# A change to a kernel

A Trainium2 kernel in raw Bass. Each change is traced through the code before it is run; then its result is given, and at the end why.

## The inputs

From the reference program:

~~~python
kernel_name = 'mk_conv_preact_d2_conv_nchw8_71512b'
_drawn_inputs = setup_inputs
def setup_inputs(seed: int = 0):
    np.random.seed(seed)
    _w = jnp.asarray
    def _rec_inputs():
        import jax
        import jax.numpy as jnp
        _gk = jax.random.key(seed)
        x = -9.629e-05 + 1 * jax.random.normal(jax.random.fold_in(_gk, 1), (8, 8, 1024, 1024), jnp.float32)
        return x
    x = _rec_inputs()
    def _L0_conv_setup():
        import jax, jax.numpy as jnp
        import numpy as np
        import math
        B, C_IN, C_OUT = (32, 8, 8)
        H, W = (1024, 1024)
        KH, KW = (3, 3)
        STRIDE = 1
        PAD = 1
        key = jax.random.key(seed)
        k1, k2, k3 = jax.random.split(key, 3)
        stdv = math.sqrt(1.0 / (C_IN * KH * KW))
        x = jax.random.normal(k1, (B, C_IN, H, W), dtype=jnp.float32)
        weight = jax.random.uniform(k2, (C_OUT, C_IN, KH, KW), dtype=jnp.float32, minval=-stdv, maxval=stdv)
        bias = jax.random.uniform(k3, (C_OUT,), dtype=jnp.float32, minval=-stdv, maxval=stdv)
        return {'input': x, 'weight': weight, 'bias': bias}
    _L0_conv_all = _L0_conv_setup()
    _L0_conv_in = {k: v for k, v in _L0_conv_all.items() if k in ('weight', 'bias', )}
    del _L0_conv_all
    def _L1_conv_setup():
        import jax, jax.numpy as jnp
        import numpy as np
        key = jax.random.key(seed)
        k1, k2, k3 = jax.random.split(key, 3)
        x = jax.random.normal(k1, (16, 8, 1024, 1024), dtype=jnp.float32)
        weight = jax.random.normal(k2, (8, 8, 3, 3), dtype=jnp.float32) * 0.1
        bias = jax.random.normal(k3, (8,), dtype=jnp.float32) * 0.1
        return {'x': x, 'weight': weight, 'bias': bias}
    _L1_conv_all = _L1_conv_setup()
    _L1_conv_in = {k: v for k, v in _L1_conv_all.items() if k in ('weight', 'bias', )}
    del _L1_conv_all
    return {
        "x": x,
        "L0_conv_weight": _L0_conv_in["weight"],
        "L0_conv_bias": _L0_conv_in["bias"],
        "L1_conv_weight": _L1_conv_in["weight"],
        "L1_conv_bias": _L1_conv_in["bias"],
    }
def setup_inputs(seed=0):
    import zlib
    import numpy as np
    out = dict(_drawn_inputs(seed))
    spreads = {}
    factors = {}
    for name, (base, spread) in spreads.items():
        noise = np.random.default_rng([zlib.crc32(name.encode()), seed]).standard_normal(out[name].shape)
        drawn = base * np.exp(spread * noise) if base else spread * noise
        out[name] = jnp.asarray(drawn.astype(out[name].dtype))
    for name, factor in factors.items():
        out[name] = (out[name] * factor).astype(out[name].dtype)
    return out
~~~

## The kernel

This version passes the check below. Lines that stand in the diff are not repeated here, as marked.

~~~python
from contextlib import ExitStack
import concourse.bass as bass
from concourse import mybir
F32 = mybir.dt.float32
ALU = mybir.AluOpType
ACT = mybir.ActivationFunctionType
AX_X = mybir.AxisListType.X
P = 128
CH = 8
IMAGES = 8
SIDE = 1024
GROUPS = 4
GROUP_CH = CH // GROUPS
GROUP_SIZE = GROUP_CH * SIDE * SIDE
EPS = 1e-5
BANK = 512
KW = 3
ROWS = P // CH
HALF = P // 2
TILE = P // 4
BLOCKS = SIDE // ROWS
UNITS = BLOCKS // 2
TRIP = 4
TRIPS = UNITS // TRIP
SLOTS = 2 * TRIP
LAST_SLOT = SLOTS - 1
PASSES = 2 * IMAGES
MAIN, ABOVE = range(2)
QUARTERS = P // TILE
HALVES = SIDE // BANK
RING = 4
EVICTS = 3
FREE = 6
STAT_ROWS = 256
# ... lines 35 to 42 stand in the diff
MEETS = (((0, 0, 2, 0), (1, 1, 3, 0), (2, 2, 3, 0), (3, 3, 3, 0)), ((2, 0, 0, 2), (3, 0, 1, 1)))
BANDS = 2 * QUARTERS * sum(len(m) for m in MEETS)
def stat_at(g):
    return [i for i in range(STATS) if STAT_UNITS[i] == g]
# ... lines 47 to 53 stand in the diff
        def sb(name, shape, dt=F32):
            return ctx.enter_context(nc.sbuf_tensor(name, shape, dt))
        def sem(name):
            return ctx.enter_context(nc.semaphore(name))
        x_tile = sb("x_tile", [P, SLOTS, SIDE + 2])
        out_tile = sb("out_tile", [P, RING, 2, SIDE])
        stat_tile = sb("stat_tile", [P, STAT_SLOTS, STAT_PARTS * BANK])
        head = sb("head", [P, SIDE])
        pad_row = sb("pad_row", [P, SIDE])
        zeros = sb("zeros", [P, SIDE])
# ... lines 64 to 102 stand in the diff
        stat_loaded = [sem(f"stat_loaded{s}") for s in range(STAT_SLOTS)]
        stat_used = sem("stat_used")
        unit_begun, results_seen = sem("unit_begun"), sem("results_seen")
# ... lines 106 to 116 stand in the diff
        def units_through(n, g):
            return 2 * UNITS * n + (g + 1)
        def blocks_through(n, g):
            return 16 * (2 * TRIPS * n + (g // TRIP + 1))
        def stores_before(n, g):
            return 32 * (2 * UNITS // RING * n + g // RING)
        def evicts_through(n, g, parts):
            return EVICTS * 2 * UNITS * n + (EVICTS * g + parts + FREE)
        block = ctx.enter_context(nc.Block())
        @block.sync
        def _(sp):
            def load_stat(n, i, used):
                s = i % STAT_SLOTS
                if used is not None:
# ... lines 131 to 138 stand in the diff
                               2 * UNITS * n + 1)
                    sp.sem_inc(rows_wanted)
                    load_stat(n + 1, i, STATS * n + (STATS + i + 1 - STAT_SLOTS))
            for i in range(STAT_SLOTS):
                load_stat(0, i, None)
            for i in range(STAT_SLOTS, STATS):
                load_stat(0, i, i + 1 - STAT_SLOTS)
            with sp.Fori(0, IMAGES - 1) as n:
                image(n)
            for s in range(RING):
# ... lines 149 to 158 stand in the diff
                made[0] += 1
                instruction.then_inc(constants, 1)
                pool.wait_ge(constants, made[0])
            pool.wait_ge(constants, 1)
# ... lines 163 to 180 stand in the diff
                if layer == 0:
                    to = mid[bass.ds(n, 1), CH * row:CH * (row + ROWS), :].rearrange("n a w -> (n a) w")
                else:
                    to = out_by_row[row:row + ROWS, bass.ds(n, 1)].rearrange("r n c w -> r (n c) w")
                pool.wait_ge(evicted, evicts_through(n, g, EVICTS if i else 1))
                pool.sem_inc(results_seen)
                pool.dma_start(to, out_tile[:, g % RING, i]).then_inc(stored[g % RING], 16)
# ... lines 188 to 194 stand in the diff
                    for i in range(2):
                        store(n, g, i)
        @block.scalar
# ... lines 198 to 203 stand in the diff
                r, lo, hi, tap = met
                act.dma_start(band[start + CH * r:start + CH * (r + 1), layer, kind, :,
                                   CH * lo:CH * (hi + 1)],
                              taps[layer, :, :, CH * tap:CH * (tap + hi - lo + 1)]) \
                   .then_inc(setup_loaded, 16)
            for layer in range(2):
                for q in range(QUARTERS):
                    for kind in (MAIN, ABOVE):
                        for met in MEETS[kind]:
                            load_taps(layer, kind, TILE * q, met)
            def rows_of(layer, n, first, rows):
                if layer == 0:
                    return x_by_row[first:first + rows, bass.ds(n, 1)].rearrange("r n c w -> r (n c) w")
                return mid[bass.ds(n, 1), CH * first:CH * (first + rows), :] \
                    .rearrange("n a w -> (n a) w")
            def load_block(layer, n, b):
                first = ROWS * b + 1
                rows = ROWS - 1 if b == BLOCKS - 1 else ROWS
                act.dma_start(x_tile[0:CH * rows, b % SLOTS, 1:SIDE + 1],
                             rows_of(layer, n, first, rows)).then_inc(rows_loaded[b % SLOTS], 16)
            def load_head(layer, n):
                act.dma_start(head[P - CH:P, :], rows_of(layer, n, 0, 1)).then_inc(head_loaded, 16)
            def load_last_pad(layer, n):
                act.wait_ge(pad_row_filled, 2 * n + (layer + 1))
                act.sem_inc(rows_asked)
                act.dma_start(x_tile[P - CH:P, LAST_SLOT, 1:SIDE + 1], pad_row[0:CH, :]) \
                    .then_inc(last_pad_loaded, 16)
            def load_next(n, g, last_image):
                layer, u = divmod(g, UNITS)
                if g == UNITS:
                    for s in range(RING):
                        act.wait_ge(stored[s], stores_before(n, UNITS + s))
                        act.sem_inc(rows_asked)
                if g == UNITS - TRIP:
                    for s in range(RING):
                        act.wait_ge(stored[s], stores_before(n, UNITS - TRIP - RING + s))
                        act.sem_inc(rows_asked)
                if layer == 1 and u == 0 and not last_image:
                    load_head(0, n + 1)
                if layer == 0 and u == RING:
                    act.wait_ge(stored[0], stores_before(n, RING))
                    act.sem_inc(rows_asked)
                    load_head(1, n)
                def load(to, of):
                    at = g + to
                    if at // UNITS < 2:
                        load_block(at // UNITS, n, 2 * (at % UNITS) + of)
                    elif not last_image:
                        load_block(0, n + 1, 2 * (at % UNITS) + of)
                if (g + TRIP - 1) % UNITS == UNITS - 1:
                    load_last_pad(layer, n)
                    load(TRIP, 0)
                    act.wait_ge(last_pad_loaded, 32 * n + 16 * (layer + 1))
                    act.sem_inc(rows_asked)
                    load(TRIP - 1, 1)
                else:
                    load(TRIP - 1, 1)
                    load(TRIP, 0)
            def evict(n, g, first_image, last_image):
                layer, u = divmod(g, UNITS)
                slot, parity = g % RING, g % 2
                act.wait_ge(conv_done, units_through(n, g))
                if g >= RING or not first_image:
                    act.wait_ge(stored[slot], stores_before(n, g))
                if layer == 0 and u >= RING:
                    act.wait_ge(mid_taken, UNITS * n + (u - RING + 1))
                if layer == 1 and u < RING:
# ... lines 271 to 286 stand in the diff
            for b in range(LAST_SLOT):
                load_block(0, 0, b)
            image(0, first_image=True)
            with act.Fori(1, IMAGES - 1) as n:
                image(n)
            image(IMAGES - 1, last_image=True)
        @block.tensor
        def _(pe):
            def sums(p):
# ... lines 296 to 317 stand in the diff
            def columns_of(parity, i, quarter, c):
                column = TILE * ((quarter + 2 * i) % 4)
                return conv[column:column + TILE, parity, i, c * BANK:(c + 1) * BANK]
            def add(parity, j, c, kw):
                first, end = c == 0 and kw == 0, c == 1 and kw == KW - 1
                for i in range(2):
                    slot = 2 * j + i
                    for q in range(QUARTERS):
                        part = slice(TILE * q, TILE * (q + 1))
                        nc.tensor.matmul(columns_of(parity, i, q, c), wts[part, MAIN, kw],
                                         rows_of(TILE * q, TILE, slot, c, kw), start=first, stop=end)
                    for q in range(QUARTERS):
                        above = (q - 1) % QUARTERS
                        part = slice(TILE * above, TILE * (above + 1))
                        last = nc.tensor.matmul(columns_of(parity, i, q, 1 - c), wts[part, ABOVE, kw],
                                                rows_of(TILE * above, TILE,
                                                        slot if q else (slot - 1) % SLOTS, 1 - c, kw),
                                                start=first, stop=end)
                return last
            def convolve(p, t, j):
                parity = j % 2
                for i in range(2):
                    pe.wait_ge(rows_loaded[2 * j + i], 16 * (TRIPS * p + t) + 16)
                pe.wait_ge(evicted, EVICTS * (UNITS * p + TRIP * t) + (EVICTS * (j - 1) + FREE))
                pe.sem_inc(unit_begun)
                for kw in range(KW):
                    last = add(parity, j, 0, kw)
                last.then_inc(half_added, 1)
                pe.wait_ge(half_added, UNITS * p + TRIP * t + (j + 1))
                pe.sem_inc(unit_begun)
                for kw in range(KW):
                    last = add(parity, j, 1, kw)
                last.then_inc(conv_done, 1)
            pe.wait_ge(setup_loaded, SETUP)
            pe.wait_ge(constants, CONSTANTS)
            with pe.Fori(0, PASSES) as p:
                sums(p)
                pe.wait_ge(pads_written, p + 1)
                pe.wait_ge(wts_ready, p + 1)
                pe.sem_inc(unit_begun)
                with pe.Fori(0, TRIPS) as t:
                    for j in range(TRIP):
# ... lines 360 to 366 stand in the diff
                return instruction.then_inc(chain, 1)
            def wait_for_all():
                dve.wait_ge(chain, begun[0] + steps[0])
            def take_x(n, i, turn):
                s = i % STAT_SLOTS
                dve.wait_ge(stat_loaded[s], 16 * (n * (STATS // STAT_SLOTS) + turn))
                for q in range(STAT_PARTS):
                    last = dve.bn_stats(bn_x[:, i * STAT_PARTS + q, :],
                                        stat_tile[:, s, q * BANK:(q + 1) * BANK])
                last.then_inc(stat_used, 1)
            def take_mid(n, u):
                for i in range(2):
                    dve.wait_ge(evicted, evicts_through(n, u, EVICTS if i else 1))
                    for h in range(HALVES):
# ... lines 381 to 487 stand in the diff
            wait_for_all()
# ... lines 489 to 495 stand in the diff
                        last = dve.bn_stats(
                            bn_x[:, bass.ds(k * (STAT_SLOTS * STAT_PARTS) + (s * STAT_PARTS + q), 1), :]
                            .rearrange("p a b -> p (a b)"),
# ... lines 499 to 504 stand in the diff
            image(IMAGES - 1, True)
def _taps(weight, np):
    return np.transpose(np.asarray(weight)[:, :, ::-1, :], (1, 3, 2, 0)).reshape(CH, KW, -1)
def _group_sums(np):
    channel, row = np.arange(P) % CH, np.arange(P) // CH
    same = (channel[:, None] // GROUP_CH) == (channel[None, :] // GROUP_CH)
    inner = (row >= 1) & (row <= ROWS - 2)
    parts = (same / (ROWS * GROUP_CH), same * inner[:, None] / GROUP_SIZE,
             same * (row == 0)[:, None] / GROUP_SIZE,
             same * (row == ROWS - 1)[:, None] / GROUP_SIZE)
    return np.ascontiguousarray(np.stack(parts, axis=1), dtype=np.float32)
def kernel(x, L0_conv_weight, L0_conv_bias, L1_conv_weight, L1_conv_bias):
    import numpy as np
    import concourse.bacc as bacc
    from concourse.bass_utils import run_bass_kernel_spmd
    biases = np.stack([np.asarray(L0_conv_bias), np.asarray(L1_conv_bias)], axis=1)
    arrays = {
        "x_dram": np.ascontiguousarray(x),
        "taps_dram": np.ascontiguousarray(np.stack([_taps(L0_conv_weight, np),
                                                    _taps(L1_conv_weight, np)])),
        "bias_dram": np.ascontiguousarray(np.tile(biases, (ROWS, 1))),
        "group_sums_dram": _group_sums(np),
    }
    nc = bacc.Bacc("TRN2", target_bir_lowering=False, num_devices=1)
    args = [nc.dram_tensor(name, a.shape, mybir.dt.from_np(a.dtype), kind="ExternalInput").ap()
            for name, a in arrays.items()]
    out = nc.dram_tensor("out_dram", (IMAGES, CH, SIDE, SIDE), F32, kind="ExternalOutput").ap()
    conv_preact_blocks(nc, *args, out)
    result = run_bass_kernel_spmd(nc, [arrays], core_ids=[0])
    return result.results[0]["out_dram"]
~~~

## The check

Each version is built for the chip and then run in the instruction-level simulator with its race detector on. The run must end, and the outputs must be finite and agree with the reference within bounds. A version can fail by a data race, a semaphore race, a deadlock, NaN or inf, wrong values, a read of memory that it has not written, or a refusal by the build. The simulator fills memory that was never written with NaN and refuses most reads of bytes that still belong to an earlier tile.

## Change 1, to the kernel above

~~~diff
--- before.py
+++ after.py
@@ -35,8 +35,13 @@
 STATS = CH * SIDE // STAT_ROWS
 STAT_SLOTS = 4
 STAT_PARTS = STAT_ROWS * SIDE // P // BANK
-PER_GROUP = STATS * STAT_PARTS // GROUPS
-MID_PARTS = UNITS * 2 * HALVES
+STAT_PAIRS = STAT_ROWS // CH // 2
+PARTS = UNITS * 2 * HALVES
+LATE = 2
+LATE_PARTS = LATE * 2 * HALVES
+SPLIT_AT = (0, PARTS - LATE_PARTS, PARTS)
+SHARES = (1 - LATE / UNITS, LATE / UNITS)
+assert STATS * STAT_PARTS == PARTS and STAT_PARTS == 2 * HALVES
 STAT_UNITS = sorted(list(range(0, 60, 2)) + [31, 33])
 STAT_AHEAD = 2
 assert len(STAT_UNITS) == STATS
@@ -47,7 +52,7 @@
 def conv_preact_blocks(nc: bass.Bass, x: bass.AP, taps: bass.AP, bias_in: bass.AP,
                        group_sums: bass.AP, out: bass.AP):
     mid = nc.dram_tensor("mid_dram", (IMAGES, SIDE * CH, SIDE), F32).ap()
-    x_rows = x.rearrange("n c h w -> (n c h) w")
+    x_by_pair = x.rearrange("n c (h a) w -> h n c (a w)", a=2)
     x_by_row = x.rearrange("n c h w -> h n c w")
     out_by_row = out.rearrange("n c h w -> h n c w")
     with ExitStack() as ctx:
@@ -64,39 +69,38 @@
         one = sb("one", [P, TILE])
         ones = sb("ones", [P, SLOTS, 2])
         band = sb("band", [P, 2, 2, KW, TILE])
-        ident = sb("ident", [P, 2, TILE])
+        ident = sb("ident", [P, 2, KW, TILE])
         is_first = sb("is_first", [P, 1])
         is_above = sb("is_above", [P, 1])
+        of_layer = sb("of_layer", [P, 2])
         same_group = sb("same_group", [P, P])
+        sum_parts = sb("sum_parts", [P, 2, P])
+        taps_in = sb("taps_in", [P, KW * KW * CH])
+        tap_sum = sb("tap_sum", [P, CH])
+        sum_taps = sb("sum_taps", [P, P])
         bias_col = sb("bias_col", [P, 2])
-        own_group = sb("own_group", [P, GROUPS])
-        mid_group = sb("mid_group", [P, GROUPS])
-        average = sb("average", [P, P])
         wts = sb("wts", [P, 2, KW, TILE])
-        plain = sb("plain", [P, 2, KW, TILE])
         bias = sb("bias", [P, 1])
-        bn_x = sb("bn_x", [P, STATS * STAT_PARTS, 6])
-        bn_mid = sb("bn_mid", [P, MID_PARTS, 6])
-        mv_x = sb("mv_x", [P, GROUPS, 2])
-        mv_mid = sb("mv_mid", [P, 2])
-        share = sb("share", [P, GROUPS])
-        mean = sb("mean", [P, GROUPS])
-        shift = sb("shift", [P, GROUPS])
-        var = sb("var", [P, GROUPS])
-        root = sb("root", [P, GROUPS])
-        rstd = sb("rstd", [P, GROUPS])
-        newton = sb("newton", [P, GROUPS])
-        picked = sb("picked", [P, 2, GROUPS])
+        bn_x = sb("bn_x", [P, PARTS, 6])
+        bn_mid = sb("bn_mid", [P, PARTS, 6])
+        mv = sb("mv", [P, 2, 2])
+        shift = sb("shift", [P, 2])
+        share = sb("share", [P, 2])
+        var = sb("var", [P, 1])
+        root = sb("root", [P, 1])
+        rstd = sb("rstd", [P, 1])
+        newton = sb("newton", [P, 1])
         own_mean = sb("own_mean", [P, 1])
         own_rstd = sb("own_rstd", [P, 1])
         taken = sb("taken", [P, 1])
         above = sb("above", [P, 1])
         conv = ctx.enter_context(nc.psum_tensor("conv", [P, 2, 2, SIDE], F32))
         setup_loaded = sem("setup_loaded")
-        SETUP = 16 * (BANDS + 2)
+        SETUP = 16 * (BANDS + 4)
         bands_zeroed = sem("bands_zeroed")
         constants = sem("constants")
-        CONSTANTS = 1 + 2 * QUARTERS + 2 + 2
+        CONSTANTS = 1 + 2 * QUARTERS + 2 + 2 + 2 + 2 * ROWS
+        tap_sums = sem("tap_sums")
         rows_loaded = [sem(f"rows_loaded{s}") for s in range(SLOTS)]
         head_loaded, last_pad_loaded = sem("head_loaded"), sem("last_pad_loaded")
         stored = [sem(f"stored{s}") for s in range(RING)]
@@ -106,11 +110,12 @@
         sums_begun = sem("sums_begun")
         rows_wanted, rows_asked = sem("rows_wanted"), sem("rows_asked")
         half_added, conv_done = sem("half_added"), sem("conv_done")
+        second_taken = sem("second_taken")
         evicted, mid_taken = sem("evicted"), sem("mid_taken")
         mean_share, mean_summed = sem("mean_share"), sem("mean_summed")
         var_share, var_summed, var_read = sem("var_share"), sem("var_summed"), sem("var_read")
         root_done = sem("root_done")
-        mean_known, pad_row_filled = sem("mean_known"), sem("pad_row_filled")
+        mean_known, above_known, pad_row_filled = sem("mean_known"), sem("above_known"), sem("pad_row_filled")
         taken_known, bias_summed = sem("taken_known"), sem("bias_summed")
         pads_written, wts_ready = sem("pads_written"), sem("wts_ready")
         chain = sem("chain")
@@ -131,8 +136,8 @@
                     sp.wait_ge(stat_used, used)
                     sp.sem_inc(rows_wanted)
                 sp.dma_start(stat_tile[:, s],
-                             x_rows[bass.ds((n * STATS + i) * STAT_ROWS, STAT_ROWS), :]
-                             .rearrange("(p a) w -> p (a w)", p=P)).then_inc(stat_loaded[s], 16)
+                             x_by_pair[STAT_PAIRS * i:STAT_PAIRS * (i + 1), bass.ds(n, 1)]
+                             .rearrange("h n c w -> h (n c) w")).then_inc(stat_loaded[s], 16)
             def image(n):
                 for i in range(STATS):
                     sp.wait_ge(conv_done, units_through(n, STAT_UNITS[i] - 1) if STAT_UNITS[i] else
@@ -149,10 +154,11 @@
                 sp.wait_ge(stored[s], stores_before(IMAGES - 1, 2 * UNITS + s))
         @block.gpsimd
         def _(pool):
-            pool.memset(ident[:, :, :], 0.0)
+            pool.memset(ident[:, :, :, :], 0.0)
+            pool.memset(of_layer[:, :], 0.0)
+            pool.memset(sum_taps[:, :], 0.0)
             pool.memset(is_first[:, :], 0.0)
             pool.memset(is_above[:, :], 0.0)
-            pool.memset(average[:, :], 1.0 / P)
             pool.memset(one[:, :], 1.0).then_inc(constants, 1)
             made = [1]
             def alone(instruction):
@@ -163,18 +169,27 @@
             for q in range(QUARTERS):
                 part = slice(TILE * q, TILE * (q + 1))
                 for kind, moved in ((MAIN, CH), (ABOVE, -3 * CH)):
-                    alone(pool.affine_select(ident[part, kind], one[part, :], [[-1, TILE]],
+                    alone(pool.affine_select(ident[part, kind, 1], one[part, :], [[-1, TILE]],
                                              ALU.is_equal, 0.0, moved, 1))
             part = slice(P - TILE, P)
             alone(pool.affine_select(is_first[part, :], one[part, 0:1], [[0, 1]],
                                      ALU.is_ge, 0.0, -3 * CH, 1))
             alone(pool.affine_select(is_above[part, :], one[part, 0:1], [[0, 1]],
                                      ALU.is_ge, 0.0, 3 * CH - 1, -1))
+            for layer in range(2):
+                part = slice(TILE * layer, TILE * (layer + 1))
+                alone(pool.affine_select(of_layer[part, layer:layer + 1], one[part, 0:1], [[0, 1]],
+                                         ALU.is_ge, 0.0, CH - 1, -1))
             pool.wait_ge(setup_loaded, SETUP)
-            alone(pool.tensor_scalar(own_group[:, :], same_group[:, 0:CH:GROUP_CH],
-                                     float(ROWS * GROUP_CH), 0.0, ALU.mult, ALU.add))
-            alone(pool.tensor_scalar(mid_group[:, :], same_group[:, 0:CH:GROUP_CH],
-                                     float(ROWS * GROUP_CH * GROUPS), 0.0, ALU.mult, ALU.add))
+            for late in range(2):
+                alone(pool.tensor_scalar(sum_parts[:, late], same_group[:, :], SHARES[late], 0.0,
+                                         ALU.mult, ALU.add))
+            pool.wait_ge(tap_sums, 2)
+            for layer in range(2):
+                part = slice(TILE * layer, TILE * layer + CH)
+                for r in range(ROWS):
+                    alone(pool.tensor_scalar(sum_taps[part, CH * r:CH * (r + 1)], tap_sum[part, :],
+                                             -1.0, 0.0, ALU.mult, ALU.add))
             def store(n, g, i):
                 layer, u = divmod(g, UNITS)
                 row = ROWS * (2 * u + i)
@@ -188,7 +203,7 @@
             with pool.Fori(0, IMAGES) as n:
                 for g in range(2 * UNITS):
                     if g % UNITS == 0:
-                        pool.wait_ge(mean_known, 2 * n + (g // UNITS + 1))
+                        pool.wait_ge(wts_ready, 2 * n + (g // UNITS + 1))
                         pool.sem_inc(results_seen)
                         pool.tensor_scalar(pad_row[0:CH, :], zeros[0:CH, :], own_mean[0:CH, 0:1],
                                            None, ALU.add).then_inc(pad_row_filled, 1)
@@ -198,6 +213,9 @@
         def _(act):
             act.dma_start(bias_col[:, :], bias_in).then_inc(setup_loaded, 16)
             act.dma_start(same_group[:, :], group_sums[:, 0, :]).then_inc(setup_loaded, 16)
+            for layer in range(2):
+                act.dma_start(taps_in[TILE * layer:TILE * layer + CH, :],
+                              taps[layer].rearrange("c k t -> c (k t)")).then_inc(setup_loaded, 16)
             act.sem_inc(evicted, FREE)
             act.wait_ge(bands_zeroed, 1)
             def load_taps(layer, kind, start, met):
@@ -271,16 +289,31 @@
                     act.wait_ge(mid_taken, UNITS * n + (UNITS + u - RING + 1))
                 act.activation(out_tile[:, slot, 0], conv[:, parity, 0], ACT.Identity,
                                bias=bias[:, 0:1]).then_inc(evicted, 1)
+                if layer == 0 and u >= UNITS - LATE:
+                    act.wait_ge(second_taken, LATE * n + (u - (UNITS - LATE) + 1))
                 act.activation(out_tile[HALF:P, slot, 1], conv[0:HALF, parity, 1], ACT.Identity,
                                bias=bias[0:HALF, 0:1]).then_inc(evicted, 1)
                 act.activation(out_tile[0:HALF, slot, 1], conv[HALF:P, parity, 1], ACT.Identity,
                                bias=bias[HALF:P, 0:1]).then_inc(evicted, 1)
                 load_next(n, g, last_image)
+            def begin(n, layer):
+                p = 2 * n + layer
+                act.wait_ge(mean_known, p + 1)
+                act.activation(x_tile[:, :, 0:SIDE + 2:SIDE + 1], ones[:, :, :], ACT.Identity,
+                               scale=own_mean[:, 0:1])
+                act.wait_ge(var_read, p + 1)
+                act.activation(root[:, :], var[:, :], ACT.Sqrt).then_inc(root_done, 1)
+                part = slice(P - TILE, P)
+                act.wait_ge(above_known, p + 1)
+                act.sem_inc(rows_asked)
+                act.wait_ge(head_loaded, 16 * (p + 1))
+                act.activation(x_tile[part, LAST_SLOT, 1:SIDE + 1], head[part, :], ACT.Identity,
+                               bias=above[part, 0:1], scale=is_first[part, 0:1]) \
+                   .then_inc(pads_written, 1)
+                act.wait_ge(wts_ready, p + 1)
             def image(n, first_image=False, last_image=False):
                 for layer in range(2):
-                    act.wait_ge(var_read, 2 * n + (layer + 1))
-                    act.activation(root[:, :], var[:, :], ACT.Sqrt).then_inc(root_done, 1)
-                    act.wait_ge(wts_ready, 2 * n + (layer + 1))
+                    begin(n, layer)
                     for u in range(UNITS):
                         evict(n, layer * UNITS + u, first_image, last_image)
             load_head(0, 0)
@@ -296,22 +329,21 @@
                 pe.wait_ge(evicted, EVICTS * UNITS * p + (FREE - EVICTS))
                 pe.wait_ge(mean_share, p + 1)
                 pe.sem_inc(unit_begun)
-                nc.tensor.matmul(conv[:, 0, 0, 0:GROUPS], average[:, :], share[:, :], start=True,
-                                 stop=True).then_inc(mean_summed, 1)
+                for late in range(2):
+                    last = nc.tensor.matmul(conv[:, 0, 0, 0:1], sum_parts[:, late], mv[:, late, 0:1],
+                                            start=(late == 0), stop=(late == 1))
+                last.then_inc(mean_summed, 1)
                 pe.wait_ge(var_share, p + 1)
                 pe.sem_inc(unit_begun)
-                nc.tensor.matmul(conv[:, 0, 0, 0:GROUPS], average[:, :], share[:, :], start=True,
-                                 stop=True).then_inc(var_summed, 1)
+                for late in range(2):
+                    last = nc.tensor.matmul(conv[:, 0, 0, 0:1], sum_parts[:, late],
+                                            share[:, late:late + 1], start=(late == 0),
+                                            stop=(late == 1))
+                last.then_inc(var_summed, 1)
                 pe.wait_ge(taken_known, p + 1)
                 pe.sem_inc(unit_begun)
-                for j in range(QUARTERS):
-                    for kind in (MAIN, ABOVE):
-                        for kw in range(KW):
-                            last = nc.tensor.matmul(
-                                conv[TILE * j:TILE * (j + 1), 0, 0, GROUPS:GROUPS + 1],
-                                plain[0:TILE, kind, kw], taken[0:TILE, :],
-                                start=(kind == MAIN and kw == 0), stop=(kind == ABOVE and kw == KW - 1))
-                last.then_inc(bias_summed, 1)
+                nc.tensor.matmul(conv[:, 0, 0, 1:2], sum_taps[:, :], taken[:, :], start=True,
+                                 stop=True).then_inc(bias_summed, 1)
             def rows_of(first, rows, slot, c, kw):
                 at = c * BANK + kw
                 return x_tile[first:first + rows, slot, at:at + BANK]
@@ -360,7 +392,7 @@
                         convolve(p, t, j)
         @block.vector
         def _(dve):
-            AT_START, FOR_IMAGE = 1, 26
+            AT_START, FOR_IMAGE = 1, 15
             begun, steps = [0], [0]
             def after_all(instruction):
                 steps[0] += 1
@@ -381,107 +413,84 @@
                         last = dve.bn_stats(bn_mid[:, (2 * u + i) * HALVES + h, :],
                                             out_tile[:, u % RING, i, h * BANK:(h + 1) * BANK])
                 last.then_inc(mid_taken, 1)
-            def mean_shares(layer):
-                if layer == 0:
-                    for g in range(GROUPS):
-                        last = dve.bn_aggr(mv_x[:, g, :],
-                                           bn_x[:, g * PER_GROUP:(g + 1) * PER_GROUP, :]
-                                           .rearrange("p a b -> p (a b)"))
-                    after_all(last)
-                    wait_for_all()
-                    dve.tensor_copy(share[:, :], mv_x[:, :, 0]).then_inc(mean_share, 1)
-                else:
-                    after_all(dve.bn_aggr(mv_mid[:, :], bn_mid[:, :, :].rearrange("p a b -> p (a b)")))
-                    wait_for_all()
-                    dve.tensor_scalar(share[:, :], mid_group[:, :], mv_mid[:, 0:1], None, ALU.mult) \
-                       .then_inc(mean_share, 1)
-            def var_shares(p, layer):
+            def take_mid_late(n, u):
+                dve.wait_ge(conv_done, units_through(n, u))
+                for i in (1, 0):
+                    if i == 0:
+                        last.then_inc(second_taken, 1)
+                        dve.wait_ge(evicted, evicts_through(n, u, 1))
+                    for h in range(HALVES):
+                        last = dve.bn_stats(bn_mid[:, (2 * u + i) * HALVES + h, :],
+                                            conv[:, u % 2, i, h * BANK:(h + 1) * BANK])
+                last.then_inc(mid_taken, 1)
+            def aggregate(bn, late):
+                return dve.bn_aggr(mv[:, late, :], bn[:, SPLIT_AT[late]:SPLIT_AT[late + 1], :]
+                                   .rearrange("p a b -> p (a b)"))
+            def sums_of(n, layer):
+                p = 2 * n + layer
                 dve.wait_ge(mean_summed, p + 1)
-                after_all(dve.tensor_copy(mean[:, :], conv[:, 0, 0, 0:GROUPS]))
-                wait_for_all()
-                if layer == 0:
-                    after_all(dve.tensor_tensor(shift[:, :], mv_x[:, :, 0], mean[:, :], ALU.subtract))
-                else:
-                    after_all(dve.tensor_scalar(shift[:, :], mean[:, :], mv_mid[:, 0:1], None,
-                                                ALU.subtract))
+                after_all(dve.tensor_copy(own_mean[:, :], conv[:, 0, 0, 0:1]))
+                wait_for_all()
+                dve.sem_inc(mean_known)
+                after_all(dve.tensor_scalar(shift[:, :], mv[:, :, 0], own_mean[:, 0:1], None,
+                                            ALU.subtract))
                 wait_for_all()
                 after_all(dve.tensor_tensor(shift[:, :], shift[:, :], shift[:, :], ALU.mult))
                 wait_for_all()
-                if layer == 0:
-                    dve.tensor_tensor(share[:, :], shift[:, :], mv_x[:, :, 1], ALU.add) \
-                       .then_inc(var_share, 1)
-                else:
-                    dve.scalar_tensor_tensor(share[:, :], shift[:, :], mv_mid[:, 1:2],
-                                             mid_group[:, :], ALU.add, ALU.mult) \
-                       .then_inc(var_share, 1)
-            def variance(p):
+                dve.tensor_tensor(share[:, :], shift[:, :], mv[:, :, 1], ALU.add) \
+                   .then_inc(var_share, 1)
+                dve.tensor_tensor(above[:, :], own_mean[:, :], is_above[:, :], ALU.mult) \
+                   .then_inc(above_known, 1)
                 dve.wait_ge(var_summed, p + 1)
-                dve.tensor_scalar(var[:, :], conv[:, 0, 0, 0:GROUPS], EPS, None, ALU.add) \
+                dve.tensor_scalar(var[:, :], conv[:, 0, 0, 0:1], EPS, None, ALU.add) \
                    .then_inc(var_read, 1)
-            def make_weights(p, layer):
-                dve.tensor_tensor(picked[:, 0], own_group[:, :], mean[:, :], ALU.mult)
                 dve.wait_ge(root_done, p + 1)
                 after_all(dve.reciprocal(rstd[:, :], root[:, :]))
                 wait_for_all()
-                dve.tensor_reduce(own_mean[:, :], picked[:, 0], AX_X, ALU.add).then_inc(mean_known, 1)
-                after_all(dve.tensor_tensor(newton[:, :], rstd[:, :], rstd[:, :], ALU.mult))
-                wait_for_all()
-                after_all(dve.tensor_tensor(newton[:, :], newton[:, :], var[:, :], ALU.mult))
-                wait_for_all()
-                dve.tensor_scalar(taken[:, :], own_mean[:, :], -1.0, None, ALU.mult)
+                after_all(dve.scalar_tensor_tensor(newton[:, :], rstd[:, :], var[:, 0:1], rstd[:, :],
+                                                   ALU.mult, ALU.mult))
+                wait_for_all()
                 after_all(dve.tensor_scalar(newton[:, :], newton[:, :], -0.5, 1.5, ALU.mult, ALU.add))
                 wait_for_all()
-                after_all(dve.tensor_tensor(rstd[:, :], rstd[:, :], newton[:, :], ALU.mult))
-                wait_for_all()
-                after_all(dve.tensor_tensor(picked[:, 1], own_group[:, :], rstd[:, :], ALU.mult))
-                wait_for_all()
-                after_all(dve.tensor_reduce(own_rstd[:, :], picked[:, 1], AX_X, ALU.add))
-                wait_for_all()
-                dve.tensor_scalar(plain[:, :, :, :], band[:, layer], own_rstd[:, 0:1], None,
-                                  ALU.mult).then_inc(taken_known, 1)
-                after_all(dve.tensor_scalar(wts[:, :, :, :], band[:, layer], own_rstd[:, 0:1], None,
-                                            ALU.mult))
-                wait_for_all()
-                dve.tensor_tensor(wts[:, :, 1], wts[:, :, 1], ident[:, :], ALU.add)
-            def write_pads(p):
-                part = slice(P - TILE, P)
-                dve.tensor_tensor(above[:, :], own_mean[:, :], is_above[:, :], ALU.mult)
-                dve.tensor_scalar(x_tile[:, :, 0:SIDE + 2:SIDE + 1], ones[:, :, :],
-                                  own_mean[:, 0:1], None, ALU.mult)
-                after_all(dve.engine_nop())
-                wait_for_all()
-                dve.wait_ge(head_loaded, 16 * (p + 1))
-                dve.tensor_scalar(x_tile[part, LAST_SLOT, 1:SIDE + 1], head[part, :],
-                                  is_first[part, 0:1], above[part, 0:1], ALU.mult, ALU.add) \
-                   .then_inc(pads_written, 1)
-            def make_bias(p, layer):
+                after_all(dve.tensor_tensor(own_rstd[:, :], rstd[:, :], newton[:, :], ALU.mult))
+                wait_for_all()
+                dve.scalar_tensor_tensor(taken[:, :], own_mean[:, :], own_rstd[:, 0:1],
+                                         of_layer[:, layer:layer + 1], ALU.mult, ALU.mult) \
+                   .then_inc(taken_known, 1)
+                dve.scalar_tensor_tensor(wts[:, :, :, :], band[:, layer], own_rstd[:, 0:1],
+                                         ident[:, :, :, :], ALU.mult, ALU.add)
                 dve.wait_ge(bias_summed, p + 1)
-                dve.tensor_scalar(bias[:, :], conv[:, 0, 0, GROUPS:GROUPS + 1],
-                                  bias_col[:, layer:layer + 1], None, ALU.add).then_inc(wts_ready, 1)
-            def sums_of(n, layer):
-                p = 2 * n + layer
-                mean_shares(layer)
-                var_shares(p, layer)
-                variance(p)
-                make_weights(p, layer)
-                write_pads(p)
-                make_bias(p, layer)
+                dve.tensor_scalar(bias[:, :], conv[:, 0, 0, 1:2], bias_col[:, layer:layer + 1], None,
+                                  ALU.add).then_inc(wts_ready, 1)
             def image(n, last_image):
                 begun[0] = FOR_IMAGE * n + AT_START
                 steps[0] = 0
-                dve.wait_ge(stat_used, STATS * n + STATS)
-                dve.sem_inc(sums_begun)
                 sums_of(n, 0)
                 for g in range(2 * UNITS):
-                    if g == UNITS:
+                    if g < UNITS - LATE:
+                        take_mid(n, g)
+                    elif g < UNITS:
+                        if g == UNITS - LATE:
+                            dve.wait_ge(mid_taken, UNITS * n + (UNITS - LATE))
+                            dve.sem_inc(sums_begun)
+                            aggregate(bn_mid, 0)
+                        take_mid_late(n, g)
+                    if g == UNITS - 1:
                         dve.wait_ge(mid_taken, UNITS * n + UNITS)
                         dve.sem_inc(sums_begun)
+                        after_all(aggregate(bn_mid, 1))
+                        wait_for_all()
+                        dve.tensor_tensor(mv[:, 1, 0:1], mv[:, 1, 0:1], bias[:, :], ALU.add) \
+                           .then_inc(mean_share, 1)
                         sums_of(n, 1)
-                    if g < UNITS:
-                        take_mid(n, g)
                     if not last_image:
                         for i in stat_at(g - STAT_AHEAD):
                             take_x(n + 1, i, i // STAT_SLOTS + 1)
+                            if i == STATS - 1:
+                                dve.wait_ge(stat_used, STATS * n + 2 * STATS)
+                                dve.sem_inc(sums_begun)
+                                aggregate(bn_x, 0)
+                                aggregate(bn_x, 1).then_inc(mean_share, 1)
                 assert steps[0] == FOR_IMAGE, steps
             dve.memset(head[:, :], 0.0)
             after_all(dve.memset(band[:, :, :, :, :], 0.0))
@@ -489,7 +498,7 @@
             dve.engine_nop().then_inc(bands_zeroed, 1)
             dve.memset(zeros[:, :], 0.0)
             dve.memset(ones[:, :, :], 1.0)
-            with dve.Fori(0, STATS // STAT_SLOTS) as k:
+            with dve.Fori(0, STATS // STAT_SLOTS - 1) as k:
                 for s in range(STAT_SLOTS):
                     dve.wait_ge(stat_loaded[s], 16 * (k + 1))
                     for q in range(STAT_PARTS):
@@ -499,6 +508,18 @@
                             stat_tile[:, s, q * BANK:(q + 1) * BANK])
                     last.then_inc(stat_used, 1)
             dve.wait_ge(setup_loaded, SETUP)
+            for layer in range(2):
+                part = slice(TILE * layer, TILE * layer + CH)
+                dve.tensor_reduce(tap_sum[part, :],
+                                  taps_in[part, :].rearrange("p (k c) -> p c k", c=CH), AX_X, ALU.add) \
+                   .then_inc(tap_sums, 1)
+            for i in range(STATS - STAT_SLOTS, STATS):
+                if i == STATS - LATE:
+                    dve.wait_ge(stat_used, STATS - LATE)
+                    aggregate(bn_x, 0)
+                take_x(0, i, STATS // STAT_SLOTS)
+            dve.wait_ge(stat_used, STATS)
+            aggregate(bn_x, 1).then_inc(mean_share, 1)
             dve.wait_ge(constants, CONSTANTS)
             with dve.Fori(0, IMAGES - 1) as n:
                 image(n, False)
~~~

### Trace

**Step 1. Hunks in order.**
- Constants: PARTS, LATE=2, SPLIT_AT, SHARES.
- `x_by_pair` changes the layout in `stat_tile`.
- Buffers: `sum_parts`, `taps_in`, `tap_sum`, `sum_taps`, `of_layer`, `mv`. SETUP, CONSTANTS, `tap_sums`.
- Semaphores `second_taken`, `above_known`.
- SP: the source of `load_stat`.
- Pool: constants, and `pad_row` now waits on `wts_ready`.
- ACT: two tap DMAs, a `second_taken` wait in `evict`, and `begin`, which writes the pads and the square root.
- PE: sums in `conv[:,0,0,0:1]` and bias in column 1.
- DVE: FOR_IMAGE 15, `take_mid_late` reading PSUM, `aggregate`, a shorter `sums_of`, moved sums, and a 7-turn first loop.

**Step 2. Sizes.** UNITS=32, STATS=32, STAT_PARTS=4, PARTS=128 and SPLIT_AT=(0,120,128). STAT_PAIRS=16, so one load is 16 pairs × 8 channels × 2048, which fills [128,2048]. Partition = 8h+c, hence channel p%8. Stats 0, 15 and 31 cover rows 0–31, 480–511 and 992–1023.

**Step 3. Is the new mean right?** `same_group` is same/32, scaled by 30/32 and 2/32. Parts 0–119 are 30 loads or units and 120–127 are two. The two matmuls accumulate with start then stop. The variance term is var+(mean−own_mean)² with the same weights, so it equals the group variance.

**Step 4. Late mid statistics lack the bias.** `conv[:, u%2, 1]` is rotated by 64 partitions, and 64%8=0, so channels and groups hold. The mean gains `bias[:, :]`, still layer 0's at that point because the rewrite closes `sums_of(n,1)`. The bias is constant per channel, so per-partition variances are unaffected.

**Step 5. Bias through tap sums.** `_taps` is (ci, kw, kh·co), 72 columns. `"p (k c) -> p c k"` reduces nine taps per co. `sum_taps[32l+ci, 8r+co]` is the negative sum, and `taken` is mean·rstd on eight partitions of the layer only. `affine_select` keeps CH−1−p≥0, eight partitions. `sum_taps` and `of_layer` are zeroed first, so no NaN enters the 128-row contraction.

**Step 6. Setup counts.** BANDS=2·4·6=48, plus `bias_col`, `same_group` and two `taps_in` loads: 52·16=SETUP. Pool: 1+8+2+2+2+32=47=CONSTANTS. Pool waits `tap_sums` 2. DVE makes both after 28 loads, and those need only SP, so there is no cycle.

**Step 7. Chain count.** `sums_of` steps: copy, shift, square, reciprocal, two newton, own_rstd = 7. Twice, plus the late aggregate, gives 15. AT_START stays 1 for the band memset.

**Step 8. Initial x statistics.** The loop takes loads 0–27. Loads 28–31 wait for `stat_loaded` 16·8. At i=30, `stat_used` is 30 and the first aggregate reads parts 0–119. At the end it is 32. For the next image, i=31 has STAT_UNITS 58, taken at g=60, with the wait 32n+64. `mean_share` becomes 1, then 2 at g=31, then 3 at g=60, matching p+1. `mv` is overwritten at g=60 long after layer 1's sums used it.

**Step 9. Can DVE and ACT collide in PSUM?** The Trainium skill's PSUM page says two engines in the same bank and quadrant at once is an error, reads included. For u=30, ACT reads i=0 while DVE reads i=1. ACT's i=1 reads wait on `second_taken` 2n+1, attached to the last i=1 `bn_stats`. DVE's i=0 reads wait `evicted` 192n+3·30+1+6, exactly the first activation of that unit. Unit 31 is the same in parity 1, with `second_taken` 2n+2. The phases never share a bank.

**Step 10. Does PE overwrite banks DVE still reads?** Unit 31 writes parity 1 while unit 30's reads are in parity 0. The next write to parity 0 is `sums(2n+1)`, which waits `mean_share`. That follows `mid_taken` 32n+32, after both late units. Parity 1 is next written in unit 33, behind the same gate.

**Step 11. Sums bank.** PE waits `evicted` 96p+3, unit 30 evicted. ACT may still read unit 31, which is parity 1. DVE's mean read is complete before `var_share`, and its variance read before `taken_known`. No bank overlap arises.

**Step 12. Is `bias` overwritten while unit 31's eviction reads it?** The bias write follows `root_done`. ACT issues the square root after unit 31's activations, and the memory page states that ScalarE's queue is strict FIFO. The write follows those reads.

**Step 13. Pads on ACT.** `own_mean` completes at the chain wait, then `sem_inc(mean_known)` fires. `mean_summed` sits behind every matmul of the previous pass, and matmuls complete in program order, so `x_tile` readers are finished. Columns 0 and 1025 are disjoint from the row DMAs' 1:1025. The slot 7 row write waits `above_known` and `head_loaded` 16(p+1). Its arithmetic, head·is_first+above, matches the removed one. `head[96:120]` is zeroed. Block 7 enters slot 7 only in `load_next` after unit 0's `conv_done`. `pads_written` is on the slot 7 row write, after the column write in the same queue. `ones`, `is_first` and `is_above` were written before DVE's signals.

**Step 14. Removed waits.** The `engine_nop` chain guarded `above`; `above_known` on its writer replaces it. The old `stat_used` wait at image start is replaced by the waits before the aggregates. Pool reads `own_mean` after `wts_ready`. Its next overwrite follows unit 31, which needed slot 7, whose load followed `last_pad_loaded` and `pad_row_filled`.

**Step 15. Cycles?** ACT's unit 30 needs `mid_taken` 27, and DVE has done 30 before the late units. ACT unit 30 part 1 does not need `second_taken`, so DVE's `evicted` wait is met. In `begin`, ACT waits mean, variance and above; DVE waits `root_done`, issued before ACT's `head_loaded` wait. Pool at unit 32 waits `wts_ready`, which needs unit 31's eviction and only earlier stores. No cycle closes.

**Step 16. Operands.** `wts` is one `scalar_tensor_tensor` on [128,2,3,32], all three contiguous and starting at partition 0. The Trainium skill does not state that instruction's dimension limit. Each run is a contiguous 192 elements. `bn_stats` takes 512 fp32 from one bank, a single PSUM input. ACT's scale and bias are [P,1] operands. The newton form is rstd·var·rstd, then −0.5/1.5, as before.

**Step 17. Forecast.** No fault was found. The riskiest new access is DVE reading `conv` beside ACT, closed by `act.wait_ge(second_taken, ...)` and `dve.wait_ge(evicted, evicts_through(n, u, 1))`. The remaining doubt is a build refusal of the four-dimensional fused weight operation. The version should pass.

Verdict before the run: it passes the check (chance of passing: 84 in 100).

### Result

The version passed the check. It also gave the right result on a Trainium2 chip.

## Why change 1 passed

A near version failed with a data race:

~~~text
PsumBankConflict: PSUM bank conflict (core 0): DVE READ(conv) and the earlier Activation READ(conv) both use PSUM bank 0, partitions 0-31, and nothing orders them: the earlier instruction is Activation instruction #216 and engine DVE is only synchronized with Activation instructions through #213.
Prior Instruction I-2141 : ACT Activation wait:S[mid_taken]>=27 out=[dt.float32@out_tile_set+4096:[[8192, 128], [1, 1024]]] in=[dt.float32@conv_set:[[4096, 128], [1, 1024]], dt.float32@bias_set:[[1, 128], [1, 1]], 1, 0] func=ActivationFunctionType.Identity  update:S[evicted]++1
[cut]
~~~

From that version to this one:

~~~diff
--- before.py
+++ after.py
@@ -111,4 +111,5 @@
         rows_wanted, rows_asked = sem("rows_wanted"), sem("rows_asked")
         half_added, conv_done = sem("half_added"), sem("conv_done")
+        second_taken = sem("second_taken")
         evicted, mid_taken = sem("evicted"), sem("mid_taken")
         mean_share, mean_summed = sem("mean_share"), sem("mean_summed")
@@ -289,4 +290,6 @@
                 act.activation(out_tile[:, slot, 0], conv[:, parity, 0], ACT.Identity,
                                bias=bias[:, 0:1]).then_inc(evicted, 1)
+                if layer == 0 and u >= UNITS - LATE:
+                    act.wait_ge(second_taken, LATE * n + (u - (UNITS - LATE) + 1))
                 act.activation(out_tile[HALF:P, slot, 1], conv[0:HALF, parity, 1], ACT.Identity,
                                bias=bias[0:HALF, 0:1]).then_inc(evicted, 1)
@@ -413,5 +416,8 @@
             def take_mid_late(n, u):
                 dve.wait_ge(conv_done, units_through(n, u))
-                for i in range(2):
+                for i in (1, 0):
+                    if i == 0:
+                        last.then_inc(second_taken, 1)
+                        dve.wait_ge(evicted, evicts_through(n, u, 1))
                     for h in range(HALVES):
                         last = dve.bn_stats(bn_mid[:, (2 * u + i) * HALVES + h, :],
~~~

The riskiest point is `take_mid_late`. For units 30 and 31 DVE reads `conv[:, u % 2, i]` directly while ACT evicts the same unit, and both wait for the same `conv_done` count; ACT's other waits, on `stored` and `mid_taken`, do not order it against DVE's reads of that unit.

In the near version DVE looped `for i in range(2)` with neither wait. Its first `bn_stats` of unit 30 could meet ACT's first activation in bank 0. The message names ACT #216, waiting `S[mid_taken]>=27`. That is u = 30, from `u - RING + 1` with n = 0. Its input is a 1024-column read of `conv`. DVE knew of ACT only through #213.

Here DVE takes i = 1 first, in banks 2 and 3, while ACT reads i = 0 in banks 0 and 1. DVE's i = 0 reads wait `evicts_through(n, u, 1)`, which is 97 at n = 0, u = 30: 6 free, 90 from thirty units, and 1 for this activation. ACT's two i = 1 reads wait `second_taken` 2n+1, carried by DVE's last i = 1 `bn_stats`. Unit 31 does the same in parity 1 with 2n+2.

The deciding rule is that two engines may not use one bank and quadrant at once, reads included. The message applies it, and the Trainium skill's PSUM page states the same for the chip. The near version on a chip: not run.

The trace in hindsight. The forecast was right. Step 9 decided it: it paired the two waits with the two i phases and obtained 192n+3·30+1+6, which recounts to 97 at n = 0. 

Recounted and correct: 52·16 for SETUP, 47 for CONSTANTS, 7+7+1 = 15 chain steps, the 7-turn first loop, `evicted` 96p+3, and `stat_used` 32n+64.

Step 16 left one doubt, whether the build takes `scalar_tensor_tensor` on [128,2,3,32]. The pass settles that, and the correct chip result settles it for the hardware. The trace's claim that ACT and DVE never share a bank agrees with both results. No step rested on a left-out line.

To carry over. When a change makes a second engine read PSUM that another engine is already evicting, check each bank and quadrant in both directions: every read by either engine must be ordered, by its own wait or through a third engine, after the other's previous access to that bank and quadrant, even when both only read.
